# A change to a kernel

A Trainium2 kernel in raw Bass. Each change is traced through the code before it is run; then its result is given, and at the end why.

## The inputs

From the reference program:

~~~python
kernel_name = 'mk_prb_d1_jaxref_r8_70d9e1'
~~~

The reference program's inputs, by name, type and shape:

~~~text
L0_attn_hidden_states: float32 [1, 2048, 256]
L0_attn_Wq: float32 [256, 256]
L0_attn_bq: float32 [256]
L0_attn_Wk: float32 [256, 256]
L0_attn_bk: float32 [256]
L0_attn_Wv: float32 [256, 256]
L0_attn_bv: float32 [256]
L0_attn_Wo: float32 [256, 256]
L0_attn_bo: float32 [256]
L0_ffn_router_w: float32 [8, 256]
L0_ffn_gate_w: float32 [8, 176, 256]
L0_ffn_up_w: float32 [8, 176, 256]
L0_ffn_down_w: float32 [8, 256, 176]
~~~

## The kernel

This version passes the check below. Parts that the changes do not touch are left out, as marked.

~~~python
from contextlib import ExitStack
import concourse.bass as bass
from concourse import mybir
ALU = mybir.AluOpType
ACT = mybir.ActivationFunctionType
AX = mybir.AxisListType
F32 = mybir.dt.float32
BF16 = mybir.dt.bfloat16
F16 = mybir.dt.float16
I32 = mybir.dt.int32
U32 = mybir.dt.uint32
P = 128
S, HID, HEADS = 2048, 256, 16
DH = HID // HEADS
NT = S // P
HC = HID // P
START = -(-S // 10)
RECENT = S // 4
NK = START + RECENT
E, I = 8, 176
IH = I // 2
EPS = 1e-5
SCALE = DH ** -0.5
NSLOT = NT + E - 1
QB = 512
NQB = S // QB
CHUNKS = [(0, P, 0), (P, START - P, 1)] + [
    (START + P * j, P, (S - RECENT) // P + j) for j in range(RECENT // P)]
NCH = len(CHUNKS)
KR = 6 * DH
KM = KR + 2
UNITS = NCH * NQB
RING = 3
VW = 32
CW = 32
LOADS = 6 * 16
ORDER = 2 * ("MSSMSSMP" + "MSSMSSMP" + "MSSMSSP")
assert (ORDER.count("S"), ORDER.count("M"), ORDER.count("P")) == (UNITS, NT, NCH)
ROUNDS = (HEADS - 4) // RING
XR = 4
EARLY_MAX = 6 * 512
EARLY_TILES = [(0, t) for t in range(NT)] + [(1, t) for t in range(NT // 2)]
TURN_AT = 16
EARLY_AT = {8: (None, 0), 9: (None, 1)}
EARLY_AT.update({9 + n: (2 * n, 2 * n + 1) for n in range(1, 3 * NT // 4)})
assert sorted(n for pair in EARLY_AT.values() for n in pair if n is not None) == list(range(len(EARLY_TILES)))
C_ID, C_TRI, C_ONE, C_CNT = 0, P, 2 * P, 3 * P
C_REV = C_CNT + NT
C_SLOT = C_REV + E
C_END = C_SLOT + NSLOT
def layer(nc, x_d, wqk_d, wv_d, wo_d, bqk_d, bvo_d, rt_d, gu_d, dn_d, tab_d, const_d,
          q_dram, k_dram, o_dram, sum_dram, recip_dram, sorted_dram, y_dram, out_d):
    with ExitStack() as ctx:
        def sb(name, shape, dt=F32):
            return ctx.enter_context(nc.sbuf_tensor(name, shape, dt))
        def sem(name):
            return ctx.enter_context(nc.semaphore(name))
        x_sb = sb("x_sb", [P, NT, HID])
        xn = sb("xn", [P, NT, HID])
        y_tok = xn
        xnT = sb("xnT", [P, HC, S])
        attnT = xnT
        tab = sb("tab", [P, 2, S])
        wqk = sb("wqk", [P, 4, HC * HID])
        wv = sb("wv", [P, HC * HID])
        wo = sb("wo", [P, HC * HID])
        rt = sb("rt", [P, HC * VW])
        bqk = sb("bqk", [P, 2 * HC])
        bvo = sb("bvo", [P, 2 * HID])
# ... lines 70 to 73 left out
        rot = probs[:, :, :].rearrange("p r (a n) -> p r a n", a=4)
        recips = tab
        q_op = [sb(f"q_op{n}", [KM, S], BF16) for n in range(RING)]
        k_op = [sb(f"k_op{n}", [KM, NK], BF16) for n in range(RING)]
        v_all = sb("v_all", [P, HEADS * NCH * VW])
        v_op = [sb(f"v_op{n}", [P, NCH * VW]) for n in range(RING)]
        o_st = [sb(f"o_st{n}", [P, QB]) for n in range(RING)]
        sum_c = sb("sum_c", [P, RING, NT])
        recip_c = sb("recip_c", [P, RING, NT])
        parts = sb("parts", [P, 2, 3, 2, QB], BF16)
        hidT_1 = sb("hidT_1", [IH, 2 * P])
        stats = sb("stats", [P, NT, 6])
# ... lines 86 to 124 left out
        last_recip = o_st[1]
# ... lines 126 to 129 left out
        lane = v_op[2][:].bitcast(I32)[:, 0:P]
        lane16 = o_st[2][:].bitcast(F16)[:, 2 * P:3 * P]
        prob = [probs[:, 0, :], dn[:, 0:S], probs[:, 1, :], probs[:, 2, :],
                wqk[:].rearrange("p w n -> p (w n)"), gu[:, 0:S]]
        ps = ctx.enter_context(nc.psum_tensor("ps", [P, 8 * 512], F32))
        def bank(n):
            return ps[:, 512 * n:512 * n + 512]
        turned_neg = ps[0:2 * NT, 2048 - P // 2:2048].bitcast(BF16)
        early_turned_neg = ps[0:2 * NT, 4096 - P // 2:4096].bitcast(BF16)
        slot_sums = bank(1)[:, 0:NSLOT]
        ident, tri, ones = (const[:, c:c + P] for c in (C_ID, C_TRI, C_ONE))
        x_in = [sem(f"x_in{g}") for g in range(4)]
        x_first = sem("x_first")
        const_in, wqk_in, tab_in = sem("const_in"), sem("wqk_in"), sem("tab_in")
        wv_in, rt_in, expert_w_in, wo_in = (sem(n) for n in ("wv_in", "rt_in", "expert_w_in", "wo_in"))
        dve_step = sem("dve_step")
        var_ready, std_ready, xn_ready = sem("var_ready"), sem("std_ready"), sem("xn_ready")
# ... lines 147 to 158 left out
        parts_stored = [sem(f"parts_stored{n}") for n in range(2)]
        v_in_psum, v_read = sem("v_in_psum"), sem("v_read")
        ones_ready, id16_ready, iota_ready = sem("ones_ready"), sem("id16_ready"), sem("iota_ready")
        lane_ready, slot_ready, slots_summed, token_ready = (
            sem(n) for n in ("lane_ready", "slot_ready", "slots_summed", "token_ready"))
        xn_stored, residual_ready, expert_ready = sem("xn_stored"), sem("residual_ready"), sem("expert_ready")
        xs_in = [sem(f"xs_in{n}") for n in range(XR)]
        ys_stored = [sem(f"ys_stored{n}") for n in range(XR)]
        xs_turned, xsT_ready, gu_done, tanh_done, half_done, hid_done = (
            sem(n) for n in ("xs_turned", "xsT_ready", "gu_done", "tanh_done", "half_done", "hid_done"))
        hid_turned, hidT_ready, down_done, ys_ready = (
            sem(n) for n in ("hid_turned", "hidT_ready", "down_done", "ys_ready"))
        gathered = sem("gathered")
        qk_loaded, v_loaded = sem("qk_loaded"), sem("v_loaded")
        q_late = [sem(f"q_late{b}") for b in range(1, NQB)]
        max_scored, max_reduced = sem("max_scored"), sem("max_reduced")
        neg_hi, neg_ready, neg_turned, neg_copied, neg_loaded = (
            sem(n) for n in ("neg_hi", "neg_ready", "neg_turned", "neg_copied", "neg_loaded"))
        scored, exp_done, pv_done, o_copied, o_stored = (
            sem(n) for n in ("scored", "exp_done", "pv_done", "o_copied", "o_stored"))
        attn_in = [sem(f"attn_in{n}") for n in range(3)]
        last_in = [sem(f"last_in{b}") for b in range(NQB)]
        last_inverted = sem("last_inverted")
        sum_stored, sum_in, recip_done, recip_stored = (
            sem(n) for n in ("sum_stored", "sum_in", "recip_done", "recip_stored"))
        attn_ready, out_proj, y_added, out_ready, out_stored = (
            sem(n) for n in ("attn_ready", "out_proj", "y_added", "out_ready", "out_stored"))
        PROJ = [(0, 0, START, 0), (0, S - RECENT, RECENT, START)] + [
            (1, QB * b, QB, QB * b) for b in range(NQB)]
        NPROJ = len(PROJ)
        LAST = NPROJ - 1
        ROT_SLOT = (2, 1, 2, 1, 2, 1)
        def proj_bank(u, odd):
            at, n = 512 * (2 * odd if u == 0 else 6 + odd), PROJ[u][2]
            return ps[:, at:at + n]
        V_ORDER = (4, 5, 0, 1, 2, 3)
        def v_bank(c):
            at = 512 * (4, 4, 5, 5, 3, 3)[c] + HID * (c % 2)
            return ps[0:CHUNKS[c][1], at:at + HID]
        def rot_of(u, first):
            r, n = ROT_SLOT[u], PROJ[u][2]
            return rot[:, r, first:4:2, 0:n]
        block = ctx.enter_context(nc.Block())
        @block.sync
        def _(sp):
            xv = x_d.rearrange("(t p) d -> p t d", p=P)
            sp.dma_start(x_sb[:, 0:2, :], xv[:, 0:2, :]).then_inc(x_first, 16)
            for g in range(4):
                t0 = 4 * g if g else 2
                sp.dma_start(x_sb[:, t0:4 * g + 4, :], xv[:, t0:4 * g + 4, :]).then_inc(x_in[g], 16)
                if g == 1:
# ... lines 210 to 216 left out
            def store_part(u, part):
                is_q, t0, n, c0 = PROJ[u]
                sp.wait_ge((hi_ready, mid_ready, lo_ready)[part], u + 1)
                dst = (q_dram if is_q else k_dram)[part, :, c0:c0 + n].rearrange("(p two) n -> p two n", two=2)
                sp.dma_start(dst, parts[:, u % 2, part, :, 0:n]).then_inc(parts_stored[u % 2], 16)
            nv = xn_dram.rearrange("(t p) d -> p t d", p=P)
# ... lines 223 to 229 left out
            sp.dma_start(dn[80:IH, :], dn_d[80:IH, :]).then_inc(expert_w_in, 16)
            sp.dma_start(wo[:], wo_d).then_inc(wo_in, 16)
            def load_q(h, slot, part, c0=0, c1=S, done=qk_loaded):
                row, times = ((0, 3), (3, 2), (5, 1))[part]
                sp.dma_start(q_op[slot][DH * row:DH * (row + times), c0:c1],
                             q_dram[part:part + 1, bass.ds(h * DH, DH), c0:c1].rearrange("a d n -> d a n"
                                                                                     ).broadcast_to([DH, times, c1 - c0])
                             ).then_inc(done, 16)
            def load_k(h, slot, part):
                row, parts_of = ((0, 3), (3, 2), (5, 1))[part]
                sp.dma_start(k_op[slot][DH * row:DH * (row + parts_of), :],
                             k_dram[0:parts_of, bass.ds(h * DH, DH), :].rearrange("c d n -> d c n")
                             ).then_inc(qk_loaded, 16)
            def load_head(h, slot):
                for part in range(3):
                    load_q(h, slot, part)
                    load_k(h, slot, part)
            def store_ys(t):
                sp.wait_ge(ys_ready, t + 1)
                sp.dma_start(y_dram[t * P:t * P + P, :], ys[t % XR][:]).then_inc(ys_stored[t % XR], 16)
            def load_q_block(b, done):
                for part in range(3):
                    load_q(0, 0, part, QB * b, QB * b + QB, done)
            for u, part in ((0, 0), (0, 1), (0, 2), (1, 0)):
                store_part(u, part)
            STORE_AT = {2 * n: ((n, 1), (n, 2)) for n in range(1, NPROJ)}
# ... lines 256 to 280 left out
            def load_neg(h, slot):
                sp.wait_ge(neg_copied, h + 1)
                sp.dma_start(q_op[slot][KR:KM, :].rearrange("s (t p) -> s t p", p=P),
                             neg_row[:, slot, :]).then_inc(neg_loaded, 16)
            def store_o(h, slot):
                sp.wait_ge(o_copied, h + 1)
                sp.dma_start(sum_dram[bass.ds(h, 1), :].rearrange("a (b n) -> (a b) n", b=NQB),
                             o_st[slot][DH:P:VW, :]).then_inc(sum_stored, 16)
                for b in range(NQB):
                    sp.dma_start(o_dram[bass.ds(h * DH, DH), QB * b:QB * b + QB],
                                 o_st[slot][VW * b:VW * b + DH, :]).then_inc(o_stored, 16)
                sp.wait_ge(sum_stored, (h + 1) * 16)
                sp.dma_start(sum_c[:, slot, :], sum_dram[bass.ds(h, 1), :].rearrange("a (p f) -> (a p) f", p=P)
                             ).then_inc(sum_in, 16)
            def store_recip(h, slot):
                sp.wait_ge(recip_done, h + 1)
                sp.dma_start(recip_dram[bass.ds(h, 1), :].rearrange("a (p f) -> (a p) f", p=P),
                             recip_c[:, slot, :]).then_inc(recip_stored, 16)
            def head_step(h, k, first=False, load=True, turn=True):
                if load:
                    if not first:
                        sp.wait_ge(scored, h * UNITS)
                    load_head(h + 2, (k + 2) % RING)
                if not first:
                    store_o(h - 1, (k - 1) % RING)
                if turn:
                    load_neg(h + 1, (k + 1) % RING)
                if not first:
                    store_recip(h - 1, (k - 1) % RING)
            def load_attn(h0, h1, done):
                m, p0, p1 = h0 * DH // P, h0 * DH % P, (h1 - 1) * DH % P + DH
                sp.wait_ge(o_stored, 16 * NQB * h1)
                sp.dma_start(attnT[p0:p1, m, :], o_dram[h0 * DH:h1 * DH, :]).then_inc(done, 16)
                sp.wait_ge(recip_stored, 16 * h1)
                for h in range(h0, h1):
                    sp.dma_start(recips[h * DH % P:h * DH % P + DH, m, :],
                                 recip_dram[h:h + 1, :].broadcast_to([DH, S])).then_inc(done, 16)
            load_neg(0, 0)
            for t in range(NSLOT - 2, NSLOT):
                store_ys(t)
            head_step(0, 0, first=True)
            head_step(1, 1)
            with sp.Fori(0, ROUNDS) as i:
                for j in range(RING):
                    head_step(i * RING + 2 + j, (2 + j) % RING)
            load_attn(0, HEADS // 2, attn_in[0])
            head_step(14, 2, load=False)
            load_attn(HEADS // 2, HEADS - 2, attn_in[1])
            head_step(15, 0, load=False, turn=False)
            load_attn(HEADS - 2, HEADS - 1, attn_in[2])
            sp.wait_ge(o_copied, HEADS)
            for b in range(NQB):
                sp.dma_start(attnT[P - DH:P, HC - 1, QB * b:QB * b + QB],
                             o_st[0][VW * b:VW * b + DH, :]).then_inc(last_in[b], 16)
            sp.wait_ge(last_inverted, 1)
            for b in range(NQB):
                sp.dma_start(recips[P - DH:P, HC - 1, QB * b:QB * b + QB],
                             last_recip[VW * b + DH:VW * b + 2 * DH, :]).then_inc(last_in[b], 16)
            ov = out_d.rearrange("(t p) d -> p t d", p=P)
            for pair in range(NT // 2):
                sp.wait_ge(out_ready, pair + 1)
                sp.dma_start(ov[:, 2 * pair:2 * pair + 2, :], x_sb[:, 2 * pair:2 * pair + 2, :]
                             ).then_inc(out_stored, 16)
            sp.wait_ge(out_stored, 16 * (NT // 2))
        @block.gpsimd
        def _(pool):
            for n in range(RING):
                pool.memset(k_op[n][KR:KM, :], 1.0).then_inc(ones_ready, 1)
                pool.wait_ge(ones_ready, n + 1)
            pool.iota(lane, [[1, P]], base=0, channel_multiplier=0).then_inc(iota_ready, 1)
            pool.wait_ge(iota_ready, 1)
            pool.iota(token_id[:], [[P, NT]], base=0, channel_multiplier=1).then_inc(iota_ready, 1)
            pool.wait_ge(iota_ready, 2)
            pool.tensor_copy(lane16, lane).then_inc(iota_ready, 1)
            pool.wait_ge(iota_ready, 3)
            pool.memset(v_all[:], 1.0).then_inc(ones_ready, 1)
            pool.wait_ge(ones_ready, RING + 1)
            def gather(t):
                if t >= XR:
                    pool.wait_ge(xs_turned, t - XR + 1)
                pool.indirect_dma_start(
                    out=xs[t % XR], out_offset=None, in_=xn_dram,
                    in_offset=bass.IndirectOffsetOnAxis(ap=token_of[:, t:t + 1], axis=0)
                ).then_inc(xs_in[t % XR], 16)
            def copy_v(h, slot):
                pool.tensor_copy(v_op[slot][:], v_all[:, bass.ds(h * (NCH * VW), NCH * VW)]
                                 ).then_inc(v_loaded, 1)
            pool.wait_ge(xn_stored, 16 * 4)
            pool.wait_ge(token_ready, 1)
            for t in range(NSLOT):
                gather(t)
                if t == 6:
                    pool.wait_ge(v_read, NCH)
                    for h in range(RING):
                        copy_v(h, h)
            pool.wait_ge(route_ready, 1)
            for n in range(XR):
                pool.wait_ge(ys_stored[n], 16 * len(range(n, NSLOT, XR)))
            pool.wait_ge(wv_in, 32)
            def gather_result(t):
                pool.indirect_dma_start(
                    out=y_tok[:, t, :], out_offset=None, in_=y_dram,
                    in_offset=bass.IndirectOffsetOnAxis(ap=row_of[:, t:t + 1], axis=0)
                ).then_inc(gathered, 16)
                pool.tensor_tensor(x_sb[:, t, :], x_sb[:, t, :], bvo[:, HID:2 * HID], ALU.add
                                   ).then_inc(residual_ready, 1)
            for h in range(RING, HEADS):
                pool.wait_ge(pv_done, (h - 2) * NCH)
                copy_v(h, h % RING)
                for t in range(2 * (h - RING), min(2 * (h - RING) + 2, NT)):
                    gather_result(t)
        @block.tensor
        def _(pe):
            def turn_pair(pair):
                b = pair % 4
                if pair >= 4:
                    pe.wait_ge(xnT_ready, pair - 3)
                if pair % 2 == 0 or pair == NT // 2 - 1:
                    pe.wait_ge(xn_ready, pair // 2 + 1)
                else:
                    pe.wait_ge(xn_on_act, pair // 2 + 1)
                for m in range(HC):
                    for j in range(2):
# ... lines 404 to 406 left out
            def logits_part(b, m):
                return pe.matmul(bank(4)[VW * b:VW * b + VW, :], rt[:, VW * m:VW * m + VW],
                                 xnT[:, m, QB * b:QB * b + QB], start=m == 0, stop=m == HC - 1)
# ... lines 410 to 428 left out
            def project_v(c):
                rows, tile = CHUNKS[c][1:]
                for m in range(HC):
                    ins = pe.matmul(v_bank(c), xnT[:, m, P * tile:P * tile + rows],
                                    wv[:, HID * m:HID * m + HID], start=m == 0, stop=m == HC - 1)
                ins.then_inc(v_in_psum, 1)
            def project(u, odds=(0, 1)):
                is_q, t0, n, _ = PROJ[u]
                for odd in odds:
                    if u >= 2:
                        pe.wait_ge(proj_read, 2 * (u - 1) + odd + 1)
                    for m in range(HC):
                        ins = pe.matmul(proj_bank(u, odd),
                                        wqk[:, is_q, HID * m + P * odd:HID * m + P * odd + P],
                                        xnT[:, m, t0:t0 + n], start=m == 0, stop=m == HC - 1)
                    ins.then_inc(proj_ready, 1)
# ... lines 445 to 450 left out
            pe.matmul(bank(7)[:, NT * E:2 * NT * E], ones, upto[:], start=True, stop=True,
                      skip_group_check=True).then_inc(rank_ready, 1)
            pe.wait_ge(wv_in, 32)
            for c in V_ORDER[:2]:
# ... lines 455 to 466 left out
            def turn_rows(t):
                slot = t % XR
                pe.wait_ge(xs_in[slot], (t // XR + 1) * 16)
                if t > 0:
                    pe.wait_ge(xsT_ready, t)
                for m in range(HC):
                    ins = pe.transpose(bank(2)[:, P * m:P * m + P], xs[slot][:, P * m:P * m + P], ident)
                ins.then_inc(xs_turned, 1)
            expert_of = {}
            def load_expert(t):
                expert_of[t] = pe.value_load(expert[0:1, bass.ds(t, 1)], min_val=0, max_val=E - 1)
            def gate_up(t, b, free=True):
                e = expert_of[t]
                pe.wait_ge(xsT_ready, t + 1)
                if free:
                    pe.wait_ge(hid_done, t - 1)
                for m in range(HC):
                    ins = pe.matmul(bank(b)[:, 0:2 * I], xsT[b][:, P * m:P * m + P],
                                    gu[:, bass.ds(e * (HC * 2 * I) + 2 * I * m, 2 * I)],
                                    start=m == 0, stop=m == HC - 1)
                ins.then_inc(gu_done, 1)
            def down(t, b, free=True):
                e = expert_of.pop(t)
                pe.wait_ge(hidT_ready, t + 1)
                if free:
                    pe.wait_ge(ys_ready, t - 1)
                else:
                    pe.wait_ge(v_read, 4 + 2 * t)
                for m in range(2):
                    ins = pe.matmul(bank(4 + b)[:, 0:HID], hidT[b][:, P * m:P * m + P],
                                    dn[:, bass.ds(e * (2 * HID) + HID * m, HID)],
                                    start=m == 0, stop=m == 1)
                ins.then_inc(down_done, 1)
            def turn_hidden(t, b):
                pe.wait_ge(hid_done, t + 1)
                if t > 0:
                    pe.wait_ge(hidT_ready, t)
                else:
                    pe.wait_ge(v_read, 2)
                for m in range(2):
                    ins = pe.transpose(bank(3)[0:IH, P * m:P * m + P], hid[b][:, IH * m:IH * m + IH], ident)
                ins.then_inc(hid_turned, 1)
            def early_max_tile(n):
                h, t = EARLY_TILES[n]
                if n:
                    pe.wait_ge(max_reduced, n)
                if n == NT:
                    pe.wait_ge(qk_loaded, 2 * LOADS)
                    pe.wait_ge(neg_copied, 1)
                if h == 0 and t in (4, 8, 12):
                    pe.wait_ge(q_late[t // 4 - 1], 3 * 16)
# ... lines 518 to 521 left out
            def max_tile(h, t, slot):
                pe.wait_ge(max_reduced, h * NT + t - 1)
                at = 1024 * (t % 2)
                if t == 3:
                    pe.wait_ge(neg_copied, h)
                if t == 1:
                    turn_neg(h - 1, (slot - 1) % RING)
                for c0, n in ((0, 512), (512, NK - 512)):
                    for r in range(0, P, CW):
                        ins = pe.matmul(ps[r:r + CW, at + c0:at + c0 + n],
                                        q_op[slot][0:KR, P * t + r:P * t + r + CW],
                                        k_op[slot][0:KR, c0:c0 + n], start=True, stop=True)
                ins.then_inc(max_scored, 1)
            def turn_neg(h, slot, into=turned_neg):
                pe.wait_ge(neg_ready, h + 1)
                pe.transpose(into, neg[:, slot, :], id16[:]).then_inc(neg_turned, 1)
# ... lines 538 to 561 left out
            PROJECT_IN = {0: (2, 1), 1: (3, 0), 2: (3, 1), 3: (4, 0), 4: (4, 1), 5: (LAST, 0), 6: (LAST, 1)}
            pe.wait_ge(proj_read, 2)
            pe.wait_ge(expert_ready, 1)
            load_expert(0)
            turn_rows(0)
            project(2, (0,))
            pe.wait_ge(expert_w_in, 48)
            for s in range(NSLOT + 2):
                expert_step(s)
            def pv(h, c, slot, head0=False):
                rows = CHUNKS[c][1]
                pe.wait_ge(exp_done, h * UNITS + NQB * (c + 1))
                if c == 0:
                    pe.wait_ge(v_loaded, h + 1)
                    if not head0:
                        pe.wait_ge(o_copied, h)
                for b in range(NQB):
                    ins = pe.matmul(bank(7)[VW * b:VW * b + VW, :], v_op[slot][0:rows, VW * c:VW * c + VW],
                                    prob[c][0:rows, QB * b:QB * b + QB],
                                    start=c == 0, stop=c == NCH - 1)
                ins.then_inc(pv_done, 1)
            def head_step(h, k, first=False, rest_of_next=True, start_after=True):
                u = j = p = 0
                for what in ORDER:
                    if what == "S":
                        c, b = divmod(u, NQB)
                        c0, rows, _ = CHUNKS[c]
                        if not (first and u < RING):
                            pe.wait_ge(exp_done, h * UNITS + u - (RING - 1))
                        if u == 0:
                            pe.wait_ge(neg_loaded, (h + 1) * 16)
                        for r in range(0, rows, CW):
                            w = min(CW, rows - r)
                            ins = pe.matmul(bank(4 + u % RING)[r:r + w, :], k_op[k][:, c0 + r:c0 + r + w],
                                            q_op[k][:, QB * b:QB * b + QB], start=True, stop=True)
                        ins.then_inc(scored, 1)
                        u += 1
                    elif what == "M":
                        if j < NT // 2 and rest_of_next:
                            max_tile(h + 1, NT // 2 + j, (k + 1) % RING)
                        if j >= NT // 2 and start_after:
                            if j == NT // 2:
                                pe.wait_ge(qk_loaded, (h + 3) * LOADS)
                            max_tile(h + 2, j - NT // 2, (k + 2) % RING)
                        if j == NT // 2 + 1 and rest_of_next and not start_after:
                            pe.wait_ge(max_reduced, (h + 2) * NT)
                            turn_neg(h + 1, (k + 1) % RING)
                        j += 1
                    else:
                        if p > 0:
                            pv(h, p - 1, k, first)
                        elif not first:
                            pv(h - 1, NCH - 1, (k - 1) % RING)
                        p += 1
            pe.wait_ge(ones_ready, RING + 1)
            pe.wait_ge(hidT_ready, NSLOT)
            pe.wait_ge(ys_ready, NSLOT)
            head_step(0, 0, first=True)
            head_step(1, 1)
            for h in range(2, HEADS - 2):
                head_step(h, h % RING)
            head_step(14, 2, start_after=False)
            head_step(15, 0, rest_of_next=False, start_after=False)
            pv(15, NCH - 1, 0)
            def out_tile(t, m):
                pe.wait_ge(attn_ready, NQB * m + t // 4 + 1)
                ins = pe.matmul(ps[:, HID * t:HID * t + HID], attnT[:, m, P * t:P * t + P],
                                wo[:, HID * m:HID * m + HID], start=m == 0 and t % 2 == 0,
                                stop=m == HC - 1, skip_group_check=True)
                if m == HC - 1 and t % 2 == 1:
                    ins.then_inc(out_proj, 1)
            pe.wait_ge(wo_in, 16)
            pe.wait_ge(neg_copied, HEADS)
            for m in range(HC):
                for t in range(NT):
                    if m == 0 and t == NT // 2:
                        pe.wait_ge(exp_done, HEADS * UNITS)
                        pe.wait_ge(o_copied, HEADS)
                    out_tile(t, m)
        @block.vector
        def _(dve):
            steps = [0]
            def step(ins):
                steps[0] += 1
                ins.then_inc(dve_step, 1)
            def settle():
                dve.wait_ge(dve_step, steps[0])
            def moments(g):
                for t in range(4 * g, 4 * g + 4):
                    if t == 0:
                        dve.wait_ge(x_first, 16)
                    elif t == 2 or t % 4 == 0:
                        dve.wait_ge(x_in[g], 16)
                    step(dve.bn_stats(stats[:, t, :], x_sb[:, t, :]))
                settle()
                for t in range(4 * g, 4 * g + 4):
                    step(dve.bn_aggr(mv[:, t, :], stats[:, t, :]))
                settle()
                dve.tensor_scalar(var[:, 4 * g:4 * g + 4], mv[:, 4 * g:4 * g + 4, 1], EPS, None,
                                  ALU.add).then_inc(var_ready, 1)
            def normalize(g):
                dve.wait_ge(std_ready, g + 1)
                step(dve.reciprocal(rstd[:, 4 * g:4 * g + 4], std[:, 4 * g:4 * g + 4]))
                settle()
                dve.scalar_tensor_tensor(shift[:, 4 * g:4 * g + 4], mv[:, 4 * g:4 * g + 4, 0], -1.0,
                                         rstd[:, 4 * g:4 * g + 4], ALU.mult, ALU.mult).then_inc(scale_ready, 1)
                for t in range(4 * g, 4 * g + (2 if g < 3 else 4)):
                    ins = dve.tensor_scalar(xn[:, t, :], x_sb[:, t, :], mv[:, t, 0:1], rstd[:, t:t + 1],
                                            ALU.subtract, ALU.mult)
                ins.then_inc(xn_ready, 1)
            step(dve.memset(tiles_upto[:], 0.0))
# ... lines 673 to 684 left out
            dve.wait_ge(xT_in_psum, NT // 2)
            dve.tensor_copy(xnT[:, :, S - 2 * P:S], bank(3).rearrange("p (m n) -> p m n", m=HC)
                            ).then_inc(last_xnT_ready, 1)
            def over_tokens(ap):
                return ap.rearrange("p (a e) -> p a e", a=1).broadcast_to([P, NT, E])
            def over_experts(ap):
                return ap.rearrange("p (t a) -> p t a", a=1).broadcast_to([P, NT, E])
# ... lines 692 to 707 left out
            dve.wait_ge(hot_ready, 1)
            dve.tensor_tensor_scan(upto[:], later[:], hot[:], 0.0, ALU.mult, ALU.add).then_inc(upto_ready, 1)
            step(dve.tensor_scalar(te["gone"][:], by_token[0], -3.0e38, None, ALU.mult))
            settle()
# ... lines 712 to 739 left out
                def over_slots(ap):
                    return ap.rearrange("p (t a) -> p t a", a=1).broadcast_to([P, NT, NSLOT])
# ... lines 742 to 753 left out
            def second_best():
                step(dve.tensor_reduce(tk["second"][:], te["rest"][:], AX.X, ALU.max))
                settle()
                dve.tensor_tensor(tk["gap"][:], tk["second"][:], tk["top"][:], ALU.subtract
                                  ).then_inc(gap_ready, 1)
            def copy_token_of():
                dve.wait_ge(slots_summed, 1)
                dve.tensor_copy(token_of[:], slot_sums).then_inc(token_ready, 1)
            def experts():
                ends = tiles_upto[:, 1:E].rearrange("p (a e) -> p a e", a=1)
                step(dve.tensor_tensor(
                    past[:], ends.broadcast_to([P, NSLOT, E - 1]),
                    const[:, C_SLOT:C_SLOT + NSLOT].rearrange("p (s a) -> p s a", a=1
                                                              ).broadcast_to([P, NSLOT, E - 1]), ALU.is_le))
                settle()
                step(dve.tensor_reduce(expert_f[:], past[:], AX.X, ALU.add))
                settle()
                dve.tensor_copy(expert[:], expert_f[:]).then_inc(expert_ready, 1)
            def weights():
                dve.wait_ge(ratio_ready, 1)
                step(dve.tensor_scalar(tk["denom"][:], tk["ratio"][:], 1.0, None, ALU.add))
                settle()
                step(dve.reciprocal(tk["weight"][:], tk["denom"][:]))
            def over_odds(u, fn):
                t0, n = PROJ[u][1:3]
                return tab[:, fn:fn + 1, t0:t0 + n].broadcast_to([P, 2, n])
            def times_cos(u):
                dve.wait_ge(proj_read, 2 * (u + 1))
                dve.tensor_tensor(rot_of(u, 0), rot_of(u, 1), over_odds(u, 0), ALU.mult).then_inc(cos_ready, 1)
            def times_sin(u):
                dve.wait_ge(cos_ready, u + 1)
                dve.tensor_tensor(rot_of(u, 1), rot_of(u, 1), over_odds(u, 1), ALU.mult).then_inc(sin_ready, 1)
            def turn(u):
                n, r = PROJ[u][2], ROT_SLOT[u]
                dve.wait_ge(sin_ready, u + 1)
                dve.tensor_tensor(rot[:, r, 0, 0:n], rot[:, r, 0, 0:n], rot[:, r, 3, 0:n], ALU.subtract
                                  ).then_inc(turned_ready, 1)
                dve.tensor_tensor(rot[:, r, 2, 0:n], rot[:, r, 2, 0:n], rot[:, r, 1, 0:n], ALU.add
                                  ).then_inc(turned_ready, 1)
            def rest(u):
                n = PROJ[u][2]
                dve.wait_ge(turned_ready, 2 * (u + 1))
                dve.wait_ge(hi_ready, u + 1)
                dve.tensor_tensor(rot_of(u, 1), rot_of(u, 0), parts[:, u % 2, 0, :, 0:n],
                                  ALU.subtract).then_inc(rest_ready, 1)
            def lowest(u):
                n = PROJ[u][2]
                dve.wait_ge(mid_ready, u + 1)
                dve.tensor_tensor(parts[:, u % 2, 2, :, 0:n], rot_of(u, 1), parts[:, u % 2, 1, :, 0:n],
                                  ALU.subtract).then_inc(lo_ready, 1)
            v_view = v_all[:].rearrange("p (h c w) -> p h c w", h=HEADS, c=NCH)
            def add_bv(n):
                c = V_ORDER[n]
                rows = CHUNKS[c][1]
                dve.wait_ge(v_in_psum, n // 2 * 2 + 2)
                dve.tensor_tensor(v_view[0:rows, :, c, 0:DH], v_bank(c).rearrange("p (h d) -> p h d", h=HEADS),
                                  bvo[0:rows, 0:HID].rearrange("p (h d) -> p h d", h=HEADS),
                                  ALU.add).then_inc(v_read, 1)
# ... lines 812 to 829 left out
            def early_reduce_tile(n):
                h, t = EARLY_TILES[n]
                dve.wait_ge(max_scored, n + 1)
                dve.tensor_reduce(mx[:, h, t:t + 1], ps[:, EARLY_MAX:EARLY_MAX + NK], AX.X, ALU.max
                                  ).then_inc(max_reduced, 1)
            def reduce_tile(h, t, slot):
                dve.wait_ge(max_scored, h * NT + t + 1)
                at = 1024 * (t % 2)
                dve.tensor_reduce(mx[:, slot, t:t + 1], ps[:, at:at + NK], AX.X, ALU.max
                                  ).then_inc(max_reduced, 1)
            def negate(h, slot):
                dve.wait_ge(max_reduced, (h + 1) * NT)
                dve.tensor_scalar(neg[:, slot, 0:NT], mx[:, slot, :], -1.0, None, ALU.mult
                                  ).then_inc(neg_hi, 1)
                dve.wait_ge(neg_hi, h + 1)
                dve.scalar_tensor_tensor(neg[:, slot, NT:2 * NT], mx[:, slot, :], -1.0,
                                         neg[:, slot, 0:NT], ALU.mult, ALU.subtract
                                         ).then_inc(neg_ready, 1)
            def copy_neg(h, slot, early=False, early0=False):
                dve.wait_ge(neg_turned, h + 1)
                if not early:
                    dve.wait_ge(neg_loaded, (h - 2) * 16)
                dve.tensor_copy(neg_row[:, slot, :], early_turned_neg if early0 else turned_neg
                                ).then_inc(neg_copied, 1)
            def expert_step(s):
                b = s % 2
# ... lines 856 to 888 left out
            def invert(h, slot):
                dve.wait_ge(sum_in, (h + 1) * 16)
                if not (isinstance(h, int) and h == 0):
                    dve.wait_ge(recip_stored, h * 16)
                dve.reciprocal(recip_c[:, slot, :], sum_c[:, slot, :]).then_inc(recip_done, 1)
            def head_step(h, k, rest_of_next=True, start_after=True, early=False):
                if rest_of_next:
                    for t in range(NT // 2, NT):
                        reduce_tile(h + 1, t, (k + 1) % RING)
                    negate(h + 1, (k + 1) % RING)
                if start_after:
                    for t in range(2):
                        reduce_tile(h + 2, t, (k + 2) % RING)
                if rest_of_next:
                    copy_neg(h + 1, (k + 1) % RING, early)
                if start_after:
                    for t in range(2, NT // 2):
                        reduce_tile(h + 2, t, (k + 2) % RING)
                if not (isinstance(h, int) and h == 0):
                    invert(h - 1, (k - 1) % RING)
            head_step(0, 0, early=True)
            head_step(1, 1, early=True)
            with dve.Fori(0, ROUNDS) as i:
                for j in range(RING):
                    head_step(i * RING + 2 + j, (2 + j) % RING)
            head_step(14, 2, start_after=False)
            def divide(m, p0, p1, b, done=None):
                rows = slice(p0, p1)
                cols = slice(QB * b, QB * b + QB)
                ins = dve.tensor_tensor(attnT[rows, m, cols], attnT[rows, m, cols], recips[rows, m, cols],
                                        ALU.mult)
                if done is not None:
                    ins.then_inc(done, 1)
            dve.wait_ge(attn_in[0], 16 * (1 + HEADS // 2))
            for b in range(NQB):
                divide(0, 0, P, b, attn_ready)
            dve.wait_ge(residual_ready, NT)
            dve.wait_ge(gathered, 16 * NT)
            for t in range(NT):
                dve.scalar_tensor_tensor(x_sb[:, t, :], y_tok[:, t, :], tk["weight"][:, t:t + 1],
                                         x_sb[:, t, :], ALU.mult, ALU.add).then_inc(y_added, 1)
            invert(14, 2)
            dve.wait_ge(attn_in[1], 16 * (1 + HEADS // 2 - 2))
            for b in range(NQB):
                divide(1, 0, P - 2 * DH, b)
            dve.wait_ge(o_copied, HEADS)
            dve.wait_ge(o_stored, 16 * NQB * (HEADS - 2))
            dve.reciprocal(last_recip[:], o_st[0][:]).then_inc(last_inverted, 1)
            dve.wait_ge(attn_in[2], 32)
            for b in range(NQB):
                dve.wait_ge(last_in[b], 32)
                divide(1, P - 2 * DH, P, b, attn_ready)
            dve.wait_ge(y_added, NT)
            for pair in range(NT // 2):
                dve.wait_ge(out_proj, pair + 1)
                both = x_sb[:, 2 * pair:2 * pair + 2, :].rearrange("p t d -> p (t d)")
                dve.tensor_tensor(both, bank(pair), both, ALU.add).then_inc(out_ready, 1)
        @block.scalar
        def _(act):
            def root(g):
                act.wait_ge(var_ready, g + 1)
                act.activation(std[:, 4 * g:4 * g + 4], var[:, 4 * g:4 * g + 4], ACT.Sqrt
                               ).then_inc(std_ready, 1)
            def copy_xT(pair):
                act.wait_ge(xT_in_psum, pair + 1)
                act.copy(xnT[:, :, 2 * P * pair:2 * P * pair + 2 * P],
                         bank(pair % 4).rearrange("p (m n) -> p m n", m=HC)).then_inc(xnT_ready, 1)
            def normalize(g):
                act.wait_ge(scale_ready, g + 1)
                for t in range(4 * g + 2, 4 * g + 4):
                    ins = act.activation(xn[:, t, :], x_sb[:, t, :], ACT.Identity, bias=shift[:, t:t + 1],
                                         scale=rstd[:, t:t + 1])
                ins.then_inc(xn_on_act, 1)
            root(0)
            for g in range(1, 4):
                root(g)
# ... lines 965 to 968 left out
            act.wait_ge(logits_T_ready, 1)
            act.copy(logits_T[:], bank(4)).then_inc(logits_T_copied, 1)
            act.wait_ge(wqk_in, 32)
            def biased(u, odd):
                is_q, _, n, _ = PROJ[u]
                col = HC * is_q + odd
                act.wait_ge(proj_ready, 2 * u + odd + 1)
                if u >= 2:
                    act.wait_ge(lo_ready, u - 1)
                act.activation(rot[:, ROT_SLOT[u], 1 + 2 * odd, 0:n], proj_bank(u, odd), ACT.Identity,
                               bias=bqk[:, col:col + 1], scale=1.0).then_inc(proj_read, 1)
            def highest(u):
                n = PROJ[u][2]
                act.wait_ge(turned_ready, 2 * (u + 1))
                if u >= 2:
                    act.wait_ge(parts_stored[u % 2], 48 * (u // 2))
                act.copy(parts[:, u % 2, 0, :, 0:n], rot_of(u, 0)).then_inc(hi_ready, 1)
            def middle(u):
                n = PROJ[u][2]
                act.wait_ge(rest_ready, u + 1)
                act.copy(parts[:, u % 2, 1, :, 0:n], rot_of(u, 1)).then_inc(mid_ready, 1)
            def copy_rows(t):
                b = t % 2
                act.wait_ge(xs_turned, t + 1)
                if t >= 2:
                    act.wait_ge(gu_done, t - 1)
                act.copy(xsT[b], bank(2)[:, 0:HC * P]).then_inc(xsT_ready, 1)
            def copy_hidden(t):
                act.wait_ge(hid_turned, t + 1)
                if t >= 2:
                    act.wait_ge(down_done, t - 1)
                act.copy(hidT[t % 2], bank(3)[0:IH, 0:2 * P]).then_inc(hidT_ready, 1)
            BIASED_AT = {2 * n: n + 2 for n in range(LAST - 1)}
            HIGH_AT = {2 * n + 1: n + 1 for n in range(LAST)}
            MID_AT = {2 * n: n for n in range(NPROJ)}
            def expert_step(s):
                b = s % 2
                if s < NSLOT:
                    act.wait_ge(gu_done, s + 1)
                    if s >= 2:
                        act.wait_ge(half_done, s - 1)
                    act.activation(th[b], bank(b)[:, 0:I], ACT.Tanh, scale=0.5).then_inc(tanh_done, 1)
                if s + 1 < NSLOT:
                    copy_rows(s + 1)
                if s in MID_AT:
                    middle(MID_AT[s])
                if s >= 2:
                    slot = (s - 2) % XR
                    act.wait_ge(down_done, s - 1)
                    if s - 2 >= XR:
                        act.wait_ge(ys_stored[slot], (s - 2) // XR * 16)
                    act.copy(ys[slot][:], bank(4 + b)[:, 0:HID]).then_inc(ys_ready, 1)
                if 1 <= s <= NSLOT:
                    copy_hidden(s - 1)
# ... lines 1023 to 1034 left out
            for s in range(NSLOT + 2):
                expert_step(s)
            def copy_o(h, slot):
                act.wait_ge(pv_done, (h + 1) * NCH)
                if not (isinstance(h, int) and h == 0):
                    act.wait_ge(o_stored, h * (16 * NQB))
                act.copy(o_st[slot][:], bank(7)).then_inc(o_copied, 1)
            def head_step(h, k, first=False):
                for u in range(UNITS):
                    c, b = divmod(u, NQB)
                    rows = CHUNKS[c][1]
                    if b == 0 and not first:
                        act.wait_ge(pv_done, h * NCH + (c + 1 - NCH))
                    act.wait_ge(scored, h * UNITS + u + 1)
                    act.activation(prob[c][0:rows, QB * b:QB * b + QB], bank(4 + u % RING)[0:rows, :],
                                   ACT.Exp, scale=SCALE).then_inc(exp_done, 1)
                    if u == NQB and not first:
                        copy_o(h - 1, (k - 1) % RING)
            head_step(0, 0, first=True)
            head_step(1, 1)
            with act.Fori(0, ROUNDS) as i:
                for j in range(RING):
                    head_step(i * RING + 2 + j, (2 + j) % RING)
            for h in (14, 15):
                head_step(h, h % RING)
            copy_o(HEADS - 1, 0)
def _tables():
    import numpy as np
    f = np.float32
    theta = f(1.0) / np.power(f(10000.0), np.arange(0, DH, 2, dtype=f) / f(DH))
    angle = np.arange(S, dtype=f)[:, None] * theta[None, :]
    sin, cos = np.sin(angle).T, np.cos(angle).T
    tab = np.stack([np.tile(cos, (P // (DH // 2), 1)), np.tile(sin, (P // (DH // 2), 1))], axis=1)
    const = np.zeros((P, C_END), f)
    const[:, C_ID:C_ID + P] = np.eye(P)
    const[:, C_TRI:C_TRI + P] = np.triu(np.ones((P, P)), 1)
    const[:, C_ONE:C_ONE + P] = 1.0
    const[:, C_CNT:C_CNT + NT] = P * np.arange(NT)
    const[:, C_REV:C_REV + E] = E - np.arange(E)
    const[:, C_SLOT:C_SLOT + NSLOT] = np.arange(NSLOT)
    return np.ascontiguousarray(tab.reshape(P, 2 * S), f), const
def kernel(L0_attn_hidden_states, L0_attn_Wq, L0_attn_bq, L0_attn_Wk, L0_attn_bk, L0_attn_Wv, L0_attn_bv,
           L0_attn_Wo, L0_attn_bo, L0_ffn_router_w, L0_ffn_gate_w, L0_ffn_up_w, L0_ffn_down_w):
    import numpy as np
    import concourse.bacc as bacc
    from concourse.bass_utils import run_bass_kernel_spmd
    split = np.arange(HID).reshape(-1, 2).T.reshape(-1)
    def turned(w):
        w = np.asarray(w)
        return w.T.reshape(HC, P, -1).transpose(1, 0, 2).reshape(P, -1)
    def column(b):
        return np.asarray(b).reshape(HC, P).T
    wk, wq, bk, bq = (np.asarray(a) for a in (L0_attn_Wk, L0_attn_Wq, L0_attn_bk, L0_attn_bq))
    gate_up = np.concatenate([np.asarray(L0_ffn_gate_w), np.asarray(L0_ffn_up_w)], axis=1)
# ... lines 1089 to 1091 left out
    arrays = {
        "x": np.asarray(L0_attn_hidden_states).reshape(S, HID),
        "wqk": np.concatenate([turned(wk[split]), turned(wq[split])], axis=1),
        "wv": turned(L0_attn_Wv),
        "wo": turned(L0_attn_Wo),
        "bqk": np.concatenate([column(bk[split]), column(bq[split])], axis=1),
        "bvo": np.concatenate([np.asarray(L0_attn_bv), np.asarray(L0_attn_bo)]).reshape(1, 2 * HID),
        "rt": np.pad(turned(L0_ffn_router_w).reshape(P, HC, E), ((0, 0), (0, 0), (0, VW - E))).reshape(P, -1),
        "gu": gate_up,
        "dn": down.reshape(IH, -1),
# ... lines 1102 to 1106 left out
    ins = [nc.dram_tensor(n, a.shape, F32, kind="ExternalInput").ap() for n, a in arrays.items()]
    scratch = [nc.dram_tensor(n, shape, dt, kind="Internal").ap() for n, shape, dt in (
        ("q_parts", (3, HID, S), BF16), ("k_parts", (3, HID, NK), BF16),
        ("attn_out", (HID, S), F32), ("softmax_sums", (HEADS, S), F32),
        ("softmax_recips", (HEADS, S), F32), ("sorted_rows", (NSLOT * P, HID), F32),
        ("sorted_results", (NSLOT * P, HID), F32))]
    out = nc.dram_tensor("out", (S, HID), F32, kind="ExternalOutput").ap()
# ... lines 1114 to 1117 left out
~~~

## The check

Each version is built for the chip and then run in the instruction-level simulator with its race detector on. The run must end, and the outputs must be finite and agree with the reference within bounds. A version can fail by a data race, a semaphore race, a deadlock, NaN or inf, wrong values, a read of memory that it has not written, or a refusal by the build. The simulator fills memory that was never written with NaN and refuses most reads of bytes that still belong to an earlier tile. The race detector takes semaphore waits and drains, with what follows from them, as order. Queue order serves between TensorE's matmuls and transposes, except in the row-tile case below; on another engine it does not order a compute instruction's write after an earlier compute instruction's read, whatever the distance. It also counts as data races, when nothing orders them, two engines on one PSUM bank and 32-partition quadrant, reads included; two matmuls from different row tiles of one tiling mode into one bank and quadrant; and two Pool instructions in which different Q7 cores both read or both write the same 16 partitions, the cores being counted from each operand's start partition. A wait on an engine's compute instruction covers its earlier compute instructions. Most reads of SBUF or PSUM bytes last written under another tensor's name are refused, padding included.

## Change 1, to the kernel above

~~~diff
--- before.py
+++ after.py
@@ -37,6 +37,9 @@
 ORDER = 2 * ("MSSMSSMP" + "MSSMSSMP" + "MSSMSSP")
 assert (ORDER.count("S"), ORDER.count("M"), ORDER.count("P")) == (UNITS, NT, NCH)
 ROUNDS = (HEADS - 4) // RING
+EARLY_OUT = 4 * 2
+OUT_SLOTS = {6 + n: n for n in range(EARLY_OUT)}
+PAIRS = [2 * b + half for half in range(2) for b in range(NQB)]
 XR = 4
 EARLY_MAX = 6 * 512
 EARLY_TILES = [(0, t) for t in range(NT)] + [(1, t) for t in range(NT // 2)]
@@ -177,7 +180,8 @@
         scored, exp_done, pv_done, o_copied, o_stored = (
             sem(n) for n in ("scored", "exp_done", "pv_done", "o_copied", "o_stored"))
         attn_in = [sem(f"attn_in{n}") for n in range(3)]
-        last_in = [sem(f"last_in{b}") for b in range(NQB)]
+        last_o_in = sem("last_o_in")
+        last_recip_in = [sem(f"last_recip_in{n}") for n in range(2)]
         last_inverted = sem("last_inverted")
         sum_stored, sum_in, recip_done, recip_stored = (
             sem(n) for n in ("sum_stored", "sum_in", "recip_done", "recip_stored"))
@@ -331,14 +335,17 @@
             sp.wait_ge(o_copied, HEADS)
             for b in range(NQB):
                 sp.dma_start(attnT[P - DH:P, HC - 1, QB * b:QB * b + QB],
-                             o_st[0][VW * b:VW * b + DH, :]).then_inc(last_in[b], 16)
-            sp.wait_ge(last_inverted, 1)
-            for b in range(NQB):
-                sp.dma_start(recips[P - DH:P, HC - 1, QB * b:QB * b + QB],
-                             last_recip[VW * b + DH:VW * b + 2 * DH, :]).then_inc(last_in[b], 16)
+                             o_st[0][VW * b:VW * b + DH, :]).then_inc(last_o_in, 16)
+            for half in range(2):
+                sp.wait_ge(last_inverted, half + 1)
+                c0 = QB // 2 * half
+                for b in range(NQB):
+                    sp.dma_start(recips[P - DH:P, HC - 1, QB * b + c0:QB * b + c0 + QB // 2],
+                                 last_recip[VW * b + DH:VW * b + 2 * DH, c0:c0 + QB // 2]
+                                 ).then_inc(last_recip_in[half], 16)
             ov = out_d.rearrange("(t p) d -> p t d", p=P)
-            for pair in range(NT // 2):
-                sp.wait_ge(out_ready, pair + 1)
+            for n, pair in enumerate(PAIRS):
+                sp.wait_ge(out_ready, n + 1)
                 sp.dma_start(ov[:, 2 * pair:2 * pair + 2, :], x_sb[:, 2 * pair:2 * pair + 2, :]
                              ).then_inc(out_stored, 16)
             sp.wait_ge(out_stored, 16 * (NT // 2))
@@ -580,6 +587,11 @@
                                     prob[c][0:rows, QB * b:QB * b + QB],
                                     start=c == 0, stop=c == NCH - 1)
                 ins.then_inc(pv_done, 1)
+            def out_tile(t, m):
+                pe.wait_ge(attn_ready, NQB if m else t // 4 + 1)
+                return pe.matmul(ps[:, HID * t:HID * t + HID], attnT[:, m, P * t:P * t + P],
+                                 wo[:, HID * m:HID * m + HID], start=m == 0 and t % 2 == 0,
+                                 stop=m == HC - 1, skip_group_check=True)
             def head_step(h, k, first=False, rest_of_next=True, start_after=True):
                 u = j = p = 0
                 for what in ORDER:
@@ -603,6 +615,12 @@
                             if j == NT // 2:
                                 pe.wait_ge(qk_loaded, (h + 3) * LOADS)
                             max_tile(h + 2, j - NT // 2, (k + 2) % RING)
+                        if h == HEADS - 1 and j in OUT_SLOTS:
+                            if OUT_SLOTS[j] == 0:
+                                pe.wait_ge(wo_in, 16)
+                                pe.wait_ge(neg_copied, HEADS)
+                                pe.wait_ge(max_reduced, HEADS * NT)
+                            out_tile(OUT_SLOTS[j], 0)
                         if j == NT // 2 + 1 and rest_of_next and not start_after:
                             pe.wait_ge(max_reduced, (h + 2) * NT)
                             turn_neg(h + 1, (k + 1) % RING)
@@ -623,21 +641,17 @@
             head_step(14, 2, start_after=False)
             head_step(15, 0, rest_of_next=False, start_after=False)
             pv(15, NCH - 1, 0)
-            def out_tile(t, m):
-                pe.wait_ge(attn_ready, NQB * m + t // 4 + 1)
-                ins = pe.matmul(ps[:, HID * t:HID * t + HID], attnT[:, m, P * t:P * t + P],
-                                wo[:, HID * m:HID * m + HID], start=m == 0 and t % 2 == 0,
-                                stop=m == HC - 1, skip_group_check=True)
-                if m == HC - 1 and t % 2 == 1:
-                    ins.then_inc(out_proj, 1)
-            pe.wait_ge(wo_in, 16)
-            pe.wait_ge(neg_copied, HEADS)
-            for m in range(HC):
-                for t in range(NT):
-                    if m == 0 and t == NT // 2:
-                        pe.wait_ge(exp_done, HEADS * UNITS)
-                        pe.wait_ge(o_copied, HEADS)
-                    out_tile(t, m)
+            pe.wait_ge(exp_done, HEADS * UNITS)
+            for t in range(EARLY_OUT, NT):
+                if t == NT - 2:
+                    pe.wait_ge(o_copied, HEADS)
+                    pe.wait_ge(last_inverted, 2)
+                out_tile(t, 0)
+            for n, pair in enumerate(PAIRS):
+                pe.wait_ge(attn_ready, NQB + n + 1)
+                for t in (2 * pair, 2 * pair + 1):
+                    ins = out_tile(t, 1)
+                ins.then_inc(out_proj, 1)
         @block.vector
         def _(dve):
             steps = [0]
@@ -931,16 +945,22 @@
             dve.wait_ge(attn_in[1], 16 * (1 + HEADS // 2 - 2))
             for b in range(NQB):
                 divide(1, 0, P - 2 * DH, b)
-            dve.wait_ge(o_copied, HEADS)
+            dve.wait_ge(pv_done, HEADS * NCH)
             dve.wait_ge(o_stored, 16 * NQB * (HEADS - 2))
-            dve.reciprocal(last_recip[:], o_st[0][:]).then_inc(last_inverted, 1)
+            for half in range(2):
+                cols = slice(QB // 2 * half, QB // 2 * half + QB // 2)
+                dve.reciprocal(last_recip[:, cols], bank(7)[:, cols]).then_inc(last_inverted, 1)
             dve.wait_ge(attn_in[2], 32)
-            for b in range(NQB):
-                dve.wait_ge(last_in[b], 32)
-                divide(1, P - 2 * DH, P, b, attn_ready)
+            dve.wait_ge(last_o_in, 16 * NQB)
+            rows = slice(P - 2 * DH, P)
+            for n, pair in enumerate(PAIRS):
+                dve.wait_ge(last_recip_in[n // NQB], 16 * NQB)
+                cols = slice(2 * P * pair, 2 * P * pair + 2 * P)
+                dve.tensor_tensor(attnT[rows, 1, cols], attnT[rows, 1, cols], recips[rows, 1, cols], ALU.mult
+                                  ).then_inc(attn_ready, 1)
             dve.wait_ge(y_added, NT)
-            for pair in range(NT // 2):
-                dve.wait_ge(out_proj, pair + 1)
+            for n, pair in enumerate(PAIRS):
+                dve.wait_ge(out_proj, n + 1)
                 both = x_sb[:, 2 * pair:2 * pair + 2, :].rearrange("p t d -> p (t d)")
                 dve.tensor_tensor(both, bank(pair), both, ALU.add).then_inc(out_ready, 1)
         @block.scalar
~~~

### Trace

1. The diff, hunk by hunk.
- Constants: `EARLY_OUT` = 8, `OUT_SLOTS` = {6:0, …, 13:7}, `PAIRS` = [0,2,4,6,1,3,5,7].
- Semaphores: `last_in[b]` is replaced by `last_o_in` and `last_recip_in[0..1]`.
- SP tail: four `o_st[0]`→`attnT` DMAs on `last_o_in`; `recips` loaded per half after `last_inverted` ≥ half+1; output stores in `PAIRS` order.
- PE: `out_tile` moves up and waits on `attn_ready` ≥ 4 for m=1, or t//4+1 for m=0.
- PE `head_step(15)`: `out_tile(0..7, 0)` at M slots j=6..13, banks 0–3.
- PE tail: tiles 8..15 with m=0 (banks 4–7), then m=1 per pair.
- DVE tail: the wait on `o_copied` ≥ 16 becomes `pv_done` ≥ 96; two reciprocals read `bank(7)` instead of `o_st[0]`; eight multiplies of 256 columns; final adds in `PAIRS` order.

2. Constants. S=2048, START=205, RECENT=512, NK=717, NCH=6, NQB=4, UNITS=24, NT=16. `ORDER` holds 2·(3+3+2)=16 M's, so j runs 0..15 and j=6..13 all occur. Tile t writes columns 256t..256t+256, which is bank t//2.

3. Are banks 0–3 free for the early `out_tile` calls? `max_tile` writes `at` = 0 or 1024 with 717 columns, so banks 0–1 or 2–3. `turned_neg` is `ps[0:32, 1984:2048]`, in bank 3. The DVE readers are `reduce_tile` (`max_reduced`) and `copy_neg` (`neg_copied`). PE waits `pe.wait_ge(neg_copied, HEADS)` and `pe.wait_ge(max_reduced, HEADS * NT)` = 256 before tile 0. DVE `head_step(14)` reduces head 15's tiles 8..15, reaching 256, and `copy_neg(15)` brings `neg_copied` to 16. Both readers are finished first. Head 15 has `rest_of_next=False, start_after=False`, so no `max_tile` writes there later.

4. Can the new waits inside head 15 hang? Tile 0 needs `attn_ready` ≥ 1, from DVE `divide(0, 0, P, b, attn_ready)` after `attn_in[0]` ≥ 144. SP issues `load_attn(0, 8, attn_in[0])` after the loop that ends at head 13; it needs `o_stored` ≥ 512 and `recip_stored` ≥ 128, both long met. DVE reaches those divides after its `head_step(14)`, whose `invert(13)` needs `store_o(13)` from SP `head_step(14)`, which needs `o_copied` ≥ 14. ACT gives that in its head 14. `copy_neg(15)` needs `neg_turned` ≥ 16, from PE head 14 at j=9. None depends on PE beyond head 14, so no cycle forms.

5. Accumulation flags in banks 0–3. `start=m == 0 and t % 2 == 0`: tile 0 starts bank 0, tile 1 writes columns 256..512 without start. The Trainium skill, "PSUM — Partial Sum Buffer", states that a first matmul clears the bits of its own bank only and that a later matmul overwrites where bits are clear. Interleaved score and `pv` matmuls start banks 4–7 only. The m=1 matmuls therefore add onto set bits, and the sums are right.

6. PE tail, banks 4–7. `pe.wait_ge(exp_done, HEADS * UNITS)` = 384 covers ACT's reads of banks 4–6 before tile 8. Tiles 14 and 15 write bank 7; at t=14 PE waits `o_copied` ≥ 16 and `last_inverted` ≥ 2, covering both readers. The write is ordered after both.

7. The new read of `bank(7)` on DVE. The last write is `pv(15, NCH - 1, 0)`, which brings `pv_done` to 16·6 = 96. DVE waits `dve.wait_ge(pv_done, HEADS * NCH)`, so the read follows the write. All 128 partitions are written (four blocks of `VW`=32). One fp32 PSUM input into SBUF is legal for VectorE.

8. Who else touches bank 7 once `pv_done` is 96? ACT ends with `copy_o(HEADS - 1, 0)`: `act.wait_ge(pv_done, (h + 1) * NCH)` = 96, `act.wait_ge(o_stored, h * (16 * NQB))` = 960, then `act.copy(o_st[slot][:], bank(7))`, all 128 partitions and 512 columns. DVE's reciprocal reads `bank(7)[:, cols]`, also all four quadrants.

9. Does any wait place the reciprocals after ACT's copy? The removed line `dve.wait_ge(o_copied, HEADS)` did so. Among the waits DVE passes before the reciprocals:
- `residual_ready`, `gathered`: Pool, last gated by `pv_done` ≥ 78.
- `invert(14)`: `sum_in` ≥ 240, from `store_o(14)`, which carries `o_copied` ≥ 15 only.
- `attn_in[1]`: heads 8..13.
- `pv_done` ≥ 96: PE waited `o_copied` ≥ 15 in `pv(15, 0)` and `exp_done` ≥ 384. ACT's copy comes after that last exp, so it is not covered.
- `o_stored` ≥ 896: heads up to 14 at most.
Nothing carries `o_copied` = 16.

10. Does any wait place ACT's copy after the reciprocals? ACT waits on `pv_done` and `o_stored` ≥ 960. The latter comes from SP `store_o(14)` in `head_step(15)`, which precedes every SP wait on `last_inverted`. ACT never waits on `last_inverted`. The two reads are unordered in both directions and both are released by the same increment. The check counts two engines on one bank and quadrant as a race, reads included; the Trainium skill, "PSUM — Partial Sum Buffer", reports ScalarE-read against VectorE-read collisions even on disjoint columns. This is a PSUM bank conflict on bank 7, missing its order on every schedule.

11. `last_recip` is `o_st[1]`. Its last use is head 13 (13 % 3 = 1), read by `store_o(13)`. The o reads of head 13 bring `o_stored` to 896; head 14's are issued only after SP waited on `recip_stored` ≥ 224 and `o_stored` ≥ 896 in `load_attn(8, 14)`. The sum read is covered through `sum_in`. The overwrite is safe.

12. New semaphores. `last_o_in`: four DMAs, waited at 64, the full count. `last_recip_in[half]`: four DMAs each, waited at 64. `last_inverted` counts 1, 2 from one engine. Each wait has a single meaning.

13. Column mapping of halves. For half 0, `recips` columns are 512b..512b+256; pair 2b covers 256·2b = 512b onward. `n // NQB` is 0 for pairs 0,2,4,6 and 1 for pairs 1,3,5,7. For n=5: pair 3, columns 768..1024, which is b=1, half 1. The second reciprocal writes columns 256..512 while the first-half DMAs read 0..256, which are disjoint.

14. `attn_ready` counts. Four from m=0, then eight, total 12. PE waits 4+n+1 for pair n: n=0 needs 5, n=7 needs 12. That wait on DVE also covers the earlier `divide(1, 0, 96, b)`. `out_proj` and `out_ready` follow `PAIRS` on PE, DVE and SP alike; DVE reads `bank(pair)` while PE writes a different bank. The multiply's two SBUF inputs both start at partition 96.

15. The bodies of `early_max_tile` and `expert_step` are partly left out; the finding does not rest on them.

16. Weighing. The build has nothing new to refuse, counts match, no wait cycle appears, and values would be right. The one fault is steps 8–10: `dve.reciprocal(last_recip[:, cols], bank(7)[:, cols])` against `act.copy(o_st[slot][:], bank(7))` for head 15, with no wait between them after `o_copied` ≥ 16 was dropped. The forecast is a data race reported on PSUM bank 7 near the end of the run.

Verdict before the run: it fails with a data race (chance of passing: 4 in 100).

### Result

The version failed with a data race.

~~~text
PsumBankConflict: PSUM bank conflict (core 0): DVE READ(ps) and the earlier Activation READ(ps) both use PSUM bank 7, partitions 0-31, and nothing orders them: the earlier instruction is Activation instruction #535 and engine DVE is only synchronized with Activation instructions through #534.
Prior Instruction I-8496 : ACT TensorCopy wait:S[o_stored]>=960 out=[dt.float32@o_st0_set:[[512, 128], [1, 512]]] in=[dt.float32@ps_set+3584:[[4096, 128], [1, 512]]]  update:S[o_copied]++1
Current Instruction I-7495 : DVE Reciprocal wait:S[o_stored]>=896 out=[dt.float32@o_st1_set:[[512, 128], [1, 256]]] in=[dt.float32@ps_set+3584:[[4096, 128], [1, 256]]]  update:S[last_inverted]++1
~~~

## Trying a fix

Steps 8 to 10 found this. I-8496 is head 15's `act.copy(o_st[slot][:], bank(7))`, instruction #535; I-7495 is the first reciprocal. DVE knows Activation only through #534. A repair that keeps both reads must order the pair; a wait before ACT's copy keeps DVE free of `o_copied`.

~~~diff
--- before.py
+++ after.py
@@ -1078,4 +1078,5 @@
             for h in (14, 15):
                 head_step(h, h % RING)
+            act.wait_ge(last_inverted, 2)
             copy_o(HEADS - 1, 0)
 def _tables():
~~~

Both reciprocals now finish reading bank 7 before ACT copies it, and two is the full count of `last_inverted`. The new risk is a deadlock, but DVE reaches the reciprocals through `pv_done` 96, `sum_in` 240, `attn_in[1]` and `o_stored` 896, none of which needs `o_copied` 16. SP waits on that count only after issuing those transfers. A second fault hidden in the new tail remains possible, though the printed counts and orders look sound. Chance of passing: 91 in 100.

The patched version passed the check.

The run confirms that ordering ACT's last copy after both reciprocals removes the race on bank 7, with no deadlock and right values in the simulator; the patched version was not run on a chip. The fault is cured, and the direct read stays. The copy, and the `o_st[0]` transfers behind it, now wait for both halves. Waiting for `o_copied` on DVE was the other place. PE's `pe.wait_ge(last_inverted, 2)` is now implied by `o_copied` 16.

## Why change 1 failed

The rule comes from the check: two engines on one PSUM bank and quadrant race, reads included. Before the change, `dve.wait_ge(o_copied, HEADS)` and a reciprocal that read `o_st[0]` in SBUF protected these lines.

A chip would be harmed when the two reads overlap in time: the Trainium skill, "PSUM — Partial Sum Buffer", reports a collision error and mostly wrong data for a ScalarE read against a VectorE read (not run for this kernel).

The trace in hindsight. Steps 8 to 10 decided it; steps 8 and 10 hold.

Step 9 has one false number: "`residual_ready`, `gathered`: Pool, last gated by `pv_done` ≥ 78". The last `gather_result` calls (t = 14, 15) fall at h = 10, behind `pv_done` ≥ (10 − 2)·6 = 48; 78 gates only `copy_v` for head 15. The conclusion stands, since neither value carries ACT's last copy.

Step 3 names only the readers of `max_tile` and `turned_neg`; printed earlier readers of banks 0–3, such as ACT's `copy_xT` and DVE's `copy_token_of`, are not in its list. The early `out_tile` calls of steps 3 to 5 remain in the patched version, which passed.

To carry over. When a read is moved from an SBUF copy to the PSUM bank it was copied from, list every other engine that touches that bank and quadrant, readers included, and find the waits, direct or through other engines, that order the two. A shared wait on the producing matmul orders neither reader against the other.
